# A change to a kernel

A Trainium2 kernel in raw Bass. Each change is traced through the code before it is run; then its result is given, and at the end why.

## The inputs

From the reference program:

~~~python
kernel_name = 'mk_xattn_ffn_d1_seqx_r2_58cb96'
~~~

The reference program's inputs, by name, type and shape:

~~~text
x: float32 [2, 2048, 512]
ctx_768: float32 [2, 77, 384]
L0_xattn_Wq: float32 [512, 512]
L0_xattn_bq: float32 [512]
L0_xattn_Wk: float32 [384, 512]
L0_xattn_bk: float32 [512]
L0_xattn_Wv: float32 [384, 512]
L0_xattn_bv: float32 [512]
L0_xattn_Wo: float32 [512, 512]
L0_xattn_bo: float32 [512]
L0_ffn_U1: float32 [512, 128]
L0_ffn_V1: float32 [128, 2048]
L0_ffn_b1: float32 [2048]
L0_ffn_U2: float32 [2048, 128]
L0_ffn_V2: float32 [128, 512]
L0_ffn_b2: float32 [512]
~~~

## The kernel

This version passes the check below. Parts that the changes do not touch are left out, as marked.

~~~python
import concourse.bass as bass
from concourse import mybir
from contextlib import ExitStack
F32 = mybir.dt.float32
F32R = mybir.dt.float32r
ALU = mybir.AluOpType
ACT = mybir.ActivationFunctionType
AX = mybir.AxisListType
P = 128
B, S, D = 2, 2048, 512
KV, CKV = 77, 384
H = 16
DH = D // H
GH = P // DH
G = H // GH
GW = GH * KV
HKV = H * KV
NCH = -(-HKV // P)
KD = D // P
KC = CKV // P
R, FF = 128, 2048
NFF = FF // P
EPS = 1e-5
CLAMP = 10000.0
SCALE = DH ** -0.5
HALF = P // 2
TAIL = HALF // GH
TA = 256
NA = B * S // TA
TPB = S // P
TB = 512
UB = TB // P
NB = B * S // TB
def num(j, b, d=0):
    return 2 * j + (b + d)
def there(total, j, b, d):
    return not isinstance(j, int) or 0 <= 2 * j + b + d < total
def shift(j, b, d):
    return j + (b + d) // 2, (b + d) % 2
def is_block(n, j, b):
    return isinstance(j, int) and 2 * j + b == n
def until(eng, sem, value):
    if not isinstance(value, int) or value > 0:
        eng.wait_ge(sem, value)
def pairs(total, body):
    for j in range(total // 2 + 1):
        body(j)
def xattn_ffn(nc, x, ctx_t, wq, wk, wv, wo, bias_cols, bv, bo, u1, v1, u2, v2, b2, out):
    x_t = x.rearrange("b (t p) d -> (b t) p d", p=P)
    y_dram = nc.dram_tensor("y_between", [B * S, D], F32).ap()
    y_t = y_dram.rearrange("(t p) d -> t p d", p=P)
    y_b = y_dram.rearrange("(n t p) d -> n p t d", p=P, t=UB)
    out_t = out.rearrange("b (t p) d -> (b t) p d", p=P)
    stack = ExitStack()
    with stack:
        def sb(name, shape, dt=F32):
            return stack.enter_context(nc.sbuf_tensor(name, shape, dt))
        def sem(name):
            return stack.enter_context(nc.semaphore(name))
        wqo_r = sb("wqo_r", [P, 2 * 2 * KD * D], F32R)
        wq_r = wqo_r[:, 0:2 * KD * D].rearrange("p (h k n) -> p h k n", h=2, k=KD)
        wo_r = wqo_r[:, 2 * KD * D:].rearrange("p (h k n) -> p h k n", h=2, k=KD)
# ... lines 63 to 79 left out
        xb = xs[:, 4 * D:].rearrange("p (s d) -> p s d", s=4)
        ss = sb("ss", [P, 2 * HKV + 2 * NCH * P])
        sc = ss[:, 0:2 * HKV].rearrange("p (s w) -> p s w", s=2)
        sn = ss[:, 2 * HKV:].rearrange("p (s w) -> p s w", s=2)
        hg = ss[:, 0:4 * TB].rearrange("p (s t) -> p s t", s=4)
        fw = sb("fw", [P, 2 * FF + KD * R + D])
        z = sb("z", [P, 2, D])
        pt = sb("pt", [P, NCH, TA])
        vrows = sb("vrows", [P, 2, B, 2, GH, DH])
        wq_f = [ss[:, h * KD * D // 2:(h + 1) * KD * D // 2].rearrange("p (k n) -> p k n", k=KD) for h in range(2)]
        wv_f = ss[:, KD * D:KD * D + KC * D].rearrange("p (k n) -> p k n", k=KC)
        wo_f = xb
        wk_f = fw[:, 0:KC * D].rearrange("p (k n) -> p k n", k=KC)
        once = sb("once", [P, UB * D])
        ctxt_f = once[:, 0:KC * B * KV].rearrange("p (k b w) -> p k b w", k=KC, b=B)
        v_f = once[0:KV, KC * B * KV:KC * B * KV + B * D].rearrange("p (r b e d) -> p r b e d", r=2, b=B, e=2)
        z2 = once[:, 0:UB * D].rearrange("p (t d) -> p t d", t=UB)
        v1_f = fw[:, 0:FF]
        u2_f = fw[:, FF:2 * FF].rearrange("p (k n) -> p k n", k=NFF)
        u1_f = fw[:, 2 * FF:2 * FF + KD * R].rearrange("p (k n) -> p k n", k=KD)
        v2_f = fw[:, 2 * FF + KD * R:]
        y_ring = [xa, fw[:, 0:UB * D].rearrange("p (t d) -> p t d", t=UB),
                  fw[:, FF:FF + UB * D].rearrange("p (t d) -> p t d", t=UB), xb]
        y_of = lambda j, b: y_ring[(2 * j + b) % 4]
        bias_row = sb("bias_row", [P, D])
        bias_c = sb("bias_c", [P, 2 * G + NFF])
        bq_c, bk_c, b1_c = bias_c[:, 0:G], bias_c[:, G:2 * G], bias_c[:, 2 * G:]
        ident = sb("ident", [P, P])
        mhalf = sb("mhalf", [P, UB])
        eps_c = sb("eps_c", [P, UB])
        stall = sb("stall", [P, 1])
        stats = sb("stats", [P, 4, 6])
# ... lines 112 to 119 left out
        bank = [stack.enter_context(nc.psum_tensor(f"bank{i}", [P, 512], F32)) for i in range(4, 8)]
        ps_s = stack.enter_context(nc.psum_tensor("ps_s", [P, 4, 512], F32))
# ... lines 122 to 125 left out
        p1_bank = lambda j, b: B4 if is_block(0, j, b) else B6
        in_x = [sem(f"in_x{i}") for i in range(4)]
        in_xb = [sem(f"in_xb{i}") for i in range(4)]
        y_out = [sem(f"y_out{i}") for i in range(4)]
        in_wk, in_wv, in_wo, in_ctx = (sem(n) for n in ("in_wk", "in_wv", "in_wo", "in_ctx"))
        in_wq = [sem(f"in_wq{i}") for i in range(2)]
        in_bias, in_bv, in_bo, in_b2 = (sem(n) for n in ("in_bias", "in_bv", "in_bo", "in_b2"))
        in_ffn, v_placed = sem("in_ffn"), sem("v_placed")
        const_ready, zeroed = sem("const_ready"), sem("zeroed")
        k_full, v_full, k_copied, v_copied = (sem(n) for n in ("k_full", "v_full", "k_copied", "v_copied"))
        wq_hi, wq_lo, wq_lo_pool, wo_hi, wo_lo = (
            sem(n) for n in ("wq_hi", "wq_lo", "wq_lo_pool", "wo_hi", "wo_lo"))
        stats_done, mv_done, var_done, rstd_done, z_done = (
# ... lines 139 to 141 left out
        s_full, s_clip, s_max, s_sub, s_exp, s_sum, s_rec, s_norm = (
            sem(n) for n in ("s_full", "s_clip", "s_max", "s_sub", "s_exp", "s_sum", "s_rec", "s_norm"))
# ... lines 144 to 146 left out
        ffn_hi = [sem(f"ffn_hi_{n}") for n in ("u1", "v1", "v2", "u2")]
        ffn_lo = [sem(f"ffn_lo_{n}") for n in ("u1", "v1", "v2", "u2")]
# ... lines 149 to 158 left out
        PASSES = ((0, 0), (0, 1), (1, 0))
        def tile_row(j, b, u):
            return 2 * j + (b * TPB + u)
        block = stack.enter_context(nc.Block())
        wq_half = lambda w, half: w[:, :, half * D // 2:(half + 1) * D // 2]
        TURNS, DOWNS = (4, 6, 8, 10), (5, 7, 9, 11)
        ADDS, STATS, NORMS = (1, 5, 9, 13), (5, 7, 9, 10), (12, 13, 14, 15)
        EARLY = 4
# ... lines 167 to 171 left out
        def _(sp):
            def held(value):
                return value if isinstance(value, int) else sp.snap(value)
            def load_x(j, b):
                jj, bb = j, b
                for u in range(2):
                    k = 2 * bb + u
                    row = held(tile_row(jj, bb, u))
                    until(sp, z_done, 2 * (2 * jj + bb - 2) + u + 1)
                    sp.dma_start(xa[:, k, :], x_t[row, :, :]).then_inc(in_x[k], 16)
            load_x(0, 0)
            sp.dma_start(ctxt_f, ctx_t).then_inc(in_ctx, 16)
            sp.dma_start(wk_f, wk).then_inc(in_wk, 16)
            for half in range(2):
                sp.dma_start(wq_f[half], wq[half]).then_inc(in_wq[half], 16)
            load_x(0, 1)
            sp.dma_start(wv_f, wv).then_inc(in_wv, 16)
            sp.dma_start(wo_f, wo).then_inc(in_wo, 16)
            load_x(1, 0)
            load_x(1, 1)
            sp.wait_ge(v_copied, 2)
            sp.wait_ge(zeroed, 1)
            for r in range(2):
                sp.dma_start(vrows[r * HALF:(r + 1) * HALF, 0, :, :, :, :].rearrange("p b e i d -> p (b e i d)"),
                             v_f[0:HALF, r, :, :, :].rearrange("p b e d -> p (b e d)")).then_inc(v_placed, 16)
            load_x(2, 0)
            v_heads = v_f.rearrange("p r b e (i d) -> p r (b e) i d", i=GH)
            for r in range(2):
                for i in range(GH):
                    p0 = r * HALF + (i + 1) * TAIL - (KV - HALF)
                    sp.dma_start(vrows[p0:p0 + KV - HALF, 1, :, :, i, :].rearrange("p b e d -> p (b e) d"),
                                 v_heads[HALF:KV, r, :, i, :]).then_inc(v_placed, 16)
            def load_ffn():
                sp.wait_ge(k_full, 1)
                sp.dma_start(v1_f, v1).then_inc(in_ffn, 16)
                sp.dma_start(u2_f, u2).then_inc(in_ffn, 16)
                sp.dma_start(u1_f, u1).then_inc(in_ffn, 16)
                sp.dma_start(v2_f, v2).then_inc(in_ffn, 16)
            def load_y(j, b):
                until(sp, outs[b], 16 * UB * (j - 1))
                if is_block(2, j, b):
                    sp.wait_ge(ffn_lo[3], 1)
                sp.dma_start(y_of(j, b), y_b[j + b * (S // TB), :, :, :]).then_inc(in_y[b], 16)
            def body(j):
                for b in range(2):
                    if is_block(0, j, b):
                        sp.wait_ge(wo_lo, 1)
                    if is_block(3, j, b):
                        load_ffn()
                    if there(NA, j, b, 3) and not (is_block(0, j, b) or is_block(1, j, b)):
                        load_x(*shift(j, b, 3))
                    if is_block(NA - 2, j, b):
                        for k in range(2):
                            sp.wait_ge(y_out[k], 16 * (TB // TA))
                        sp.wait_ge(z_done, 2 * NA)
                        load_y(0, 0)
                    if is_block(NA, j, b):
                        for k in range(2, 4):
                            sp.wait_ge(y_out[k], 16 * (TB // TA))
                        sp.wait_ge(ffn_lo[1], 1)
                        load_y(0, 1)
                    if there(NA, j, b, -2):
                        for u in range(2):
                            k = 2 * b + u
                            row = held(tile_row(j - 1, b, u))
                            sp.wait_ge(y_done, 2 * num(j, b, -2) + u + 1)
                            sp.dma_start(y_t[row, :, :], xb[:, k, :]).then_inc(y_out[k], 16)
                    if there(NA, j, b, 0):
                        for u in range(2):
                            k = 2 * b + u
                            row = held(tile_row(j, b, u))
                            until(sp, y_out[k], 16 * j)
                            sp.dma_start(xb[:, k, :], x_t[row, :, :]).then_inc(in_xb[k], 16)
            pairs(NA, body)
            for k in range(4):
                sp.wait_ge(y_out[k], 16 * (NA // 2))
            def body2(j):
                for b in range(2):
                    if there(NB, j, b, 2):
                        load_y(j + 1, b)
                    if there(NB, j, b, -1):
                        jj, bb = shift(j, b, -1)
                        for t in range(UB):
                            row = UB * jj + (bb * TPB + t)
                            sp.wait_ge(o2_done, UB * num(j, b, -1) + t + 1)
                            sp.dma_start(out_t[row, :, :], y_of(jj, bb)[:, t, :])\
                              .then_inc(outs[bb], 16)
            for j in range(NB // 2 + 1):
                body2(j)
            for b in range(2):
                sp.wait_ge(outs[b], 16 * UB * (NB // 2))
        @block.gpsimd
        def _(pool):
# ... lines 265 to 271 left out
            def rstd_of(j, b):
                n = 2 * j + b
                pool.wait_ge(mv_done, 2 * n + 2)
                until(pool, z_done, 2 * n - 2)
                pool.tensor_tensor(var_e[:, 2 * b:2 * b + 2], mv[:, 2 * b:2 * b + 2, 1], eps_c[:, 0:2],
                                   ALU.add).then_inc(var_done, 1)
                pool.wait_ge(var_done, n + 1)
                pool.tensor_tensor(rstd[:, 2 * b:2 * b + 2], var_e[:, 2 * b:2 * b + 2], mhalf[:, 0:2],
                                   ALU.pow).then_inc(rstd_done, 1)
# ... lines 281 to 290 left out
            def subtract_max(j, b, u):
                k = 2 * b + u
                pool.wait_ge(s_max, 2 * num(j, b) + u + 1)
                pool.tensor_tensor(heads(u), heads(u),
                                   smax[:, k, :].unsqueeze(2).broadcast_to([P, H, KV]),
                                   ALU.subtract).then_inc(s_sub, 1)
            def normalise(j, b, u):
                k, s = 2 * b + u, 2 * num(j, b) + u
                pool.wait_ge(s_rec, s + 1)
                until(pool, pt_full, 3 * (s - 1))
                pool.tensor_tensor(sn[:, u, 0:H * HALF].rearrange("p (h w) -> p h w", h=H), heads(u)[:, :, 0:HALF],
                                   rsum[:, k, :].unsqueeze(2).broadcast_to([P, H, HALF]), ALU.mult)
                grouped = lambda t: t.rearrange("p (i g) w -> p i g w", i=GH)
                pool.tensor_tensor(sn[:, u, H * HALF:].rearrange("p (g i w) -> p i g w", g=G, i=GH),
                                   grouped(heads(u)[:, :, KV - TAIL:KV]),
                                   grouped(rsum[:, k, :].unsqueeze(2).broadcast_to([P, H, TAIL])),
                                   ALU.mult).then_inc(s_norm, 1)
            def x_plus_bo(j, b, u):
                k = 2 * b + u
                if is_block(0, j, b) and u == 0:
                    pool.wait_ge(in_bo, 16)
                pool.wait_ge(in_xb[k], 16 * (j + 1))
                pool.tensor_tensor(xb[:, k, :], xb[:, k, :], bias_row[:, :], ALU.add).then_inc(xb_done, 1)
            def rstd2_of(j, b):
                n = 2 * j + b
                pool.wait_ge(mv2, UB * (n + 1))
                until(pool, z2_done, UB * n)
                pool.tensor_tensor(var_b[:, :, 0], mv_b[:, :, 1], eps_c[:, :], ALU.add).then_inc(var2, 1)
                pool.wait_ge(var2, n + 1)
                pool.tensor_tensor(rstd_b[:, :, 0], var_b[:, :, 0], mhalf[:, :], ALU.pow).then_inc(rstd2, 1)
            def body(j):
                for b in range(2):
                    if there(NA, j, b, -1):
                        normalise(*shift(j, b, -1), 1)
                    if is_block(1, j, b):
                        rstd_of(1, 1)
                    if there(NA, j, b, 0):
                        subtract_max(j, b, 0)
                    if is_block(NA - 1, j, b):
                        rstd2_of(0, 0)
                    if there(NA, j, b, -1):
                        x_plus_bo(*shift(j, b, -1), 0)
                        x_plus_bo(*shift(j, b, -1), 1)
                    if is_block(0, j, b):
                        rstd_of(1, 0)
                        normalise(0, 0, 0)
                    if there(NA, j, b, 0):
                        subtract_max(j, b, 1)
                        if not is_block(0, j, b):
                            normalise(j, b, 0)
                    if there(NA, j, b, 3) and not is_block(0, j, b):
                        rstd_of(*shift(j, b, 3))
            pairs(NA, body)
            def y_plus_b2(j, b, t):
                if is_block(0, j, b) and t == 0:
                    pool.wait_ge(in_b2, 16)
                pool.wait_ge(z2_done, UB * (2 * j + b) + t + 1)
                y = y_of(j, b)[:, t, :]
                pool.tensor_tensor(y, y, bias_row[:, :], ALU.add).then_inc(yb_done, 1)
            rstd2_of(0, 1)
            def body2(j):
# ... lines 352 to 360 left out
                        if c in ADDS and there(NB, j, b, 0):
                            y_plus_b2(j, b, ADDS.index(c))
            for j in range(NB // 2 + 1):
                body2(j)
        @block.scalar
        def _(act):
            act.dma_start(bias_c[:, :], bias_cols).then_inc(in_bias, 16)
            def turned_z(j, b):
                n = 2 * j + b
                for u in range(2):
                    bk_ = z_bank(j, b, u)
                    act.wait_ge(zt_full, 2 * n + u + 1)
                    act.activation(zt[:, 0, :, u * P:(u + 1) * P],
                                   bk_[:, :].rearrange("p (k t) -> p k t", k=KD), ACT.Copy).then_inc(zt_hi, 1)
            def q_copy(j, b, half):
                n = 2 * j + b
                act.wait_ge(q_full, 2 * n + half + 1)
                for i in range(2):
                    g = 2 * half + i
                    last = act.activation(qt[:, b, g, :], B4[:, i * TA:(i + 1) * TA], ACT.Identity,
                                          bias=bq_c[:, g:g + 1])
                last.then_inc(q_done, 1)
            for half in range(2):
                act.wait_ge(in_wq[half], 16)
                act.activation(wq_half(wq_r[:, 0, :, :], half), wq_f[half], ACT.Copy).then_inc(wq_hi, 1)
                if half == 0:
                    turned_z(0, 0)
            act.dma_start(bias_row[:, :], bv.partition_broadcast(P)).then_inc(in_bv, 16)
            act.wait_ge(in_bias, 16)
            q_copy(0, 0, 0)
            q_copy(0, 0, 1)
            turned_z(0, 1)
            act.wait_ge(in_wo, 16)
            act.activation(wo_r[:, 0, :, :], wo_f, ACT.Copy).then_inc(wo_hi, 1)
            def copy_probs(j, b, u, parts):
                s = 2 * (2 * j + b) + u
                for part in parts:
                    c0, bk_ = 4 * part, (B5, B6, B5)[part]
                    nch = min(4, NCH - c0)
                    act.wait_ge(pt_full, 3 * s + (part + 1))
                    act.activation(pt[:, c0:c0 + nch, u * P:(u + 1) * P],
                                   bk_[:, 0:nch * P].rearrange("p (c t) -> p c t", c=nch),
                                   ACT.Copy).then_inc(pt_copied, 1)
            def exponent(j, b, u):
                act.wait_ge(s_sub, 2 * num(j, b) + u + 1)
                act.activation(sc[:, u, :], sc[:, u, :], ACT.Exp).then_inc(s_exp, 1)
            def heads_high(j, b):
                n = 2 * j + b
                act.wait_ge(pv_full, n + 1)
                for half, bk_ in ((0, B5), (1, B6)):
                    act.activation(ot[:, 0, half::2, :],
                                   bk_[:, :].rearrange("p (e t) -> p e t", e=2), ACT.Copy).then_inc(ot_hi, 1)
            def ffn_high(i):
                hi, src = ((u1_r[:, 0, :, :], u1_f), (v1_r[:, 0, :], v1_f), (v2_r[:, 0, :], v2_f),
                           (u2_r[:, 0, :, :], u2_f))[i]
                act.activation(hi, src, ACT.Copy).then_inc(ffn_hi[i], 1)
            def turned_z2(j, b, t):
                act.wait_ge(z2t_full, UB * (2 * j + b) + t + 1)
                act.activation(z2t[:, 0, :, t * P:(t + 1) * P],
                               z2_bank(j, b, t).rearrange("p (k t) -> p k t", k=KD),
                               ACT.Copy).then_inc(z2t_hi, 1)
            def p1_high(j, b):
                act.wait_ge(p1_full, 2 * j + b + 1)
                act.activation(p1t[:, b, 0, :], p1_bank(j, b)[:, :], ACT.Copy).then_inc(p1_hi, 1)
            def body(j):
                for b in range(2):
                    before, after = there(NA, j, b, -1), there(NA, j, b, 1)
                    for u in range(2):
                        if u == 0 and after:
                            q_copy(*shift(j, b, 1), 0)
                        if before:
                            copy_probs(*shift(j, b, -1), u, (0, 1))
                        if is_block(NA, j, b) and u == 0:
                            ffn_high(1)
                            p1_high(0, 0)
                        if u == 1 and after:
                            q_copy(*shift(j, b, 1), 1)
                        if before:
                            copy_probs(*shift(j, b, -1), u, (2,))
                        if u == 0 and is_block(0, j, b):
                            act.wait_ge(v_copied, 2)
                            act.dma_start(bias_row[:, :], bo.partition_broadcast(P)).then_inc(in_bo, 16)
                        if u == 0 and there(NA, j, b, 0):
                            exponent(j, b, 0)
                    if there(NA, j, b, 2):
                        turned_z(j + 1, b)
                    if is_block(NA - 2, j, b):
                        act.wait_ge(q_full, 2 * NA)
# ... lines 449 to 457 left out
                    if is_block(NA, j, b):
                        gelu(0, 0, 0)
                        gelu(0, 0, 1)
                        act.wait_ge(xb_done, 2 * NA)
                        act.dma_start(bias_row[:, :], b2.partition_broadcast(P)).then_inc(in_b2, 16)
                    if before:
                        heads_high(*shift(j, b, -1))
# ... lines 465 to 508 left out
        def _(dve):
            def norm_stats(j, b, u):
                k = 2 * b + u
                n = 2 * (2 * j + b) + u
                dve.wait_ge(in_x[k], 16 * (j + 1))
                until(dve, z_done, n - 3)
                dve.bn_stats(stats[:, k, :], xa[:, k, :]).then_inc(stats_done, 1)
                dve.wait_ge(stats_done, n + 1)
                dve.memset(stall[:, :], 0.0)
                dve.bn_aggr(mv[:, k, :], stats[:, k, :]).then_inc(mv_done, 1)
            def norm_z(j, b):
                n = 2 * j + b
                dve.wait_ge(rstd_done, n + 1)
                for u in range(2):
                    k = 2 * b + u
                    until(dve, zt_full, 2 * n + u - 1)
                    dve.tensor_scalar(z[:, u, :], xa[:, k, :], mv[:, k, 0:1], rstd[:, k:k + 1],
                                      ALU.subtract, ALU.mult).then_inc(z_done, 1)
            def turned_z(j, b, us=(0, 1)):
                n = 2 * j + b
                for u in us:
                    bk_ = z_bank(j, b, u)
                    dve.wait_ge(zt_hi, 2 * n + u + 1)
                    dve.tensor_tensor(zt[:, 1, :, u * P:(u + 1) * P],
                                      bk_[:, :].rearrange("p (k t) -> p k t", k=KD),
                                      zt[:, 0, :, u * P:(u + 1) * P].bitcast(F32),
                                      ALU.subtract).then_inc(zt_lo, 1)
            def v_sum(b):
                dve.wait_ge(v_full, b + 1)
                halves = lambda t: t[0:KV, :].rearrange("p (e r d) -> p r e d", e=2, r=2)
                dve.tensor_tensor(v_f[:, :, b, :, :], halves((B5, B7)[b]), halves(bias_row),
                                  ALU.add).then_inc(v_copied, 1)
            norm_stats(0, 0, 0)
            norm_stats(0, 0, 1)
            norm_z(0, 0)
            dve.wait_ge(wq_hi, 1)
            dve.tensor_tensor(wq_half(wq_r[:, 1, :, :], 0), wq_f[0],
                              wq_half(wq_r[:, 0, :, :], 0).bitcast(F32), ALU.subtract).then_inc(wq_lo, 1)
            turned_z(0, 0)
            dve.wait_ge(k_full, 1)
            dve.wait_ge(in_bias, 16)
            for g in range(G):
                src = ps_s[:, g // 3, (g % 3) * B * KV:(g % 3 + 1) * B * KV]
                last = dve.tensor_scalar(kt[:, g, :, :].rearrange("p b w -> p (b w)"), src,
                                         bk_c[:, g:g + 1], SCALE, ALU.add, ALU.mult)
            last.then_inc(k_copied, 1)
            norm_stats(0, 1, 0)
            norm_stats(0, 1, 1)
            norm_z(0, 1)
            dve.wait_ge(in_bv, 16)
            v_sum(0)
            turned_z(0, 1)
            def clip(j, b, u):
                s = 2 * (2 * j + b) + u
                dve.wait_ge(s_full, s + 1)
                until(dve, s_norm, s - 1)
                dve.tensor_scalar(sc[:, u, :].rearrange("p (g w) -> p g w", g=G), ps_s[:, :, 0:GW],
                                  CLAMP, -CLAMP, ALU.min, ALU.max).then_inc(s_clip, 1)
            def heads(u):
                return sc[:, u, :].rearrange("p (h w) -> p h w", h=H)
            def maxima(j, b, u):
                k, s = 2 * b + u, 2 * (2 * j + b) + u
                dve.wait_ge(s_clip, s + 1)
                dve.tensor_reduce(smax[:, k, :], heads(u), AX.X, ALU.max).then_inc(s_max, 1)
            def sums(j, b, u):
                k, s = 2 * b + u, 2 * (2 * j + b) + u
                dve.wait_ge(s_exp, s + 1)
                dve.tensor_reduce(ssum[:, k, :], heads(u), AX.X, ALU.add).then_inc(s_sum, 1)
                dve.wait_ge(s_sum, s + 1)
                dve.reciprocal(rsum[:, k, :], ssum[:, k, :]).then_inc(s_rec, 1)
            def heads_low(j, b):
                n = 2 * j + b
                for half, bk_ in ((0, B5), (1, B6)):
                    dve.wait_ge(ot_hi, 2 * n + half + 1)
                    dve.tensor_tensor(ot[:, 1, half::2, :],
                                      bk_[:, :].rearrange("p (e t) -> p e t", e=2),
                                      ot[:, 0, half::2, :].bitcast(F32),
                                      ALU.subtract).then_inc(ot_lo, 1)
# ... lines 587 to 609 left out
            def turned_z2(j, b, t):
                dve.wait_ge(z2t_hi, UB * (2 * j + b) + t + 1)
                dve.tensor_tensor(z2t[:, 1, :, t * P:(t + 1) * P],
                                  z2_bank(j, b, t).rearrange("p (k t) -> p k t", k=KD),
# ... lines 614 to 625 left out
                dve.wait_ge(h_hi, 8 * num(j, b) + c // 2 + 1)
                dve.tensor_tensor(hs[:, c % 4, 1, :], hg[:, c % 4, :],
                                  hs[:, c % 4, 0, :].bitcast(F32), ALU.subtract).then_inc(h_lo, 1)
            def first_blocks():
                clip(0, 0, 0)
                maxima(0, 0, 0)
                v_sum(1)
                norm_stats(1, 0, 0)
                norm_stats(1, 0, 1)
                clip(0, 0, 1)
                norm_z(1, 0)
                sums(0, 0, 0)
                maxima(0, 0, 1)
                turned_z(1, 0)
                clip(0, 1, 0)
                norm_stats(1, 1, 0)
                sums(0, 0, 1)
                maxima(0, 1, 0)
                norm_stats(1, 1, 1)
                clip(0, 1, 1)
                norm_z(1, 1)
                maxima(0, 1, 1)
                sums(0, 1, 0)
                turned_z(1, 1)
                norm_stats(2, 0, 0)
                norm_stats(2, 0, 1)
                sums(0, 1, 1)
                heads_low(0, 0)
            def body(j):
                if isinstance(j, int) and j == 0:
                    first_blocks()
                    return
                for b in range(2):
                    here, before = there(NA, j, b, 0), there(NA, j, b, -1)
# ... lines 660 to 751 left out
        def _(pe):
            def product(ps, lhs, rhs, first=True, last=True):
                for i, (a, c) in enumerate(PASSES):
                    mm = pe.matmul(ps, lhs(a), rhs(c), start=first and i == 0,
                                   stop=last and i == len(PASSES) - 1)
                return mm
            def turn_z(j, b, us=(0, 1)):
                n = 2 * j + b
                for u in us:
                    bk_ = z_bank(j, b, u)
                    pe.wait_ge(z_done, 2 * n + u + 1)
                    if u == 0:
                        if isinstance(j, int) and n < 3:
                            until(pe, zt_lo, 2 * n - 1)
                        else:
                            pe.wait_ge(pt_copied, 6 * n - 13)
                    elif is_block(2, j, b):
                        pe.wait_ge(v_copied, 2)
                    elif is_block(3, j, b):
                        pe.wait_ge(zt_lo, 2 * n)
                    else:
                        until(pe, q_done, 2 * n)
                    for k in range(KD):
                        last = pe.transpose(bk_[:, k * P:(k + 1) * P], z[:, u, k * P:(k + 1) * P],
                                            ident[:, :])
                    last.then_inc(zt_full, 1)
            def project_q(j, b, half):
                n = 2 * j + b
                pe.wait_ge(zt_lo, 2 * n + 2)
                if half:
                    pe.wait_ge(q_done, 2 * n + 1)
                elif is_block(2, j, b) or is_block(3, j, b):
                    pe.wait_ge(q_done, 2 * n)
                for i in range(2):
                    g = 2 * half + i
                    for k in range(KD):
                        last = product(B4[:, i * TA:(i + 1) * TA],
                                       lambda a: wq_r[:, a, k, g * P:(g + 1) * P],
                                       lambda a: zt[:, a, k, :], k == 0, k == KD - 1)
                last.then_inc(q_full, 1)
            def scores(j, b, u):
                n = 2 * j + b
                pe.wait_ge(q_done, 2 * n + 2)
                until(pe, s_clip, 2 * n + u)
                for g in range(G):
                    for i in range(GH):
                        rows = slice(i * DH, (i + 1) * DH)
                        last = pe.matmul(ps_s[:, i, g * KV:(g + 1) * KV], qt[rows, b, g, u * P:(u + 1) * P],
                                         kt[rows, g, b, :])
                last.then_inc(s_full, 1)
            def turn_probs(j, b, u, parts):
                n = 2 * j + b
                s = 2 * n + u
                for part in parts:
                    bk_ = (B5, B6, B5)[part]
                    if part == 0:
                        pe.wait_ge(s_norm, s + 1)
                        if u == 0 and isinstance(j, int) and n == 0:
                            pe.wait_ge(v_copied, 1)
                        elif u == 0:
                            pe.wait_ge(ot_lo, 2 * n - 1)
                        else:
                            pe.wait_ge(pt_copied, 3 * s)
                    elif part == 1 and u == 0:
                        if isinstance(j, int) and n == 0:
                            pe.wait_ge(zt_lo, 5)
                        else:
                            pe.wait_ge(ot_lo, 2 * n)
                    elif part == 2:
                        pe.wait_ge(pt_copied, 3 * s + 1)
                    for c in range(4 * part, min(4 * part + 4, NCH)):
                        last = pe.transpose(bk_[:, (c % 4) * P:(c % 4 + 1) * P],
                                            sn[:, u, c * P:(c + 1) * P], ident[:, :])
                    last.then_inc(pt_full, 1)
            def weigh_values(j, b):
                n = 2 * j + b
                pe.wait_ge(pt_copied, 6 * n + 6)
                if there(NA, j, b, 3):
                    pe.wait_ge(zt_lo, 2 * (n + 3) + 1)
                for e in range(2):
                    for part in range(2):
                        for i in range(GH):
                            c = 2 * GH + e if part else 2 * i + e
                            for r, bk_ in ((0, B5), (1, B6)):
                                rows = slice(r * HALF, (r + 1) * HALF)
                                last = pe.matmul(bk_[i * DH:(i + 1) * DH, e * TA:(e + 1) * TA],
                                                 vrows[rows, part, b, e, i, :], pt[rows, c, :],
                                                 start=part == 0, stop=part == 1)
                last.then_inc(pv_full, 1)
# ... lines 841 to 848 left out
            def turn_z2(j, b, t):
                n = 2 * j + b
                pe.wait_ge(z2_done, UB * n + t + 1)
                if is_block(0, j, b):
                    until(pe, z2t_lo, t - 1)
                elif t == 0:
                    until(pe, p1_lo, n)
                else:
                    pe.wait_ge(z2t_lo, UB * n + t)
                for k in range(KD):
                    last = pe.transpose(z2_bank(j, b, t)[:, k * P:(k + 1) * P], z2[:, t, k * P:(k + 1) * P],
                                        ident[:, :])
                last.then_inc(z2t_full, 1)
            def project_u1(j, b):
                n = 2 * j + b
                pe.wait_ge(z2t_lo, UB * (n + 1))
                for k in range(KD):
                    last = product(p1_bank(j, b)[:, :], lambda a: u1_r[:, a, k, :], lambda a: z2t[:, a, k, :],
                                   k == 0, k == KD - 1)
                last.then_inc(p1_full, 1)
            def v_product(b):
                for k in range(KC):
                    last = pe.matmul((B5, B7)[b][0:KV, :], ctxt_f[:, k, b, :], wv_f[:, k, :],
                                     start=k == 0, stop=k == KC - 1)
                last.then_inc(v_full, 1)
            def keep_warm(n):
                for i in range(n):
                    pe.transpose(B6[:, 0:P], ident[:, :], ident[:, :])
            pe.wait_ge(const_ready, 4)
            keep_warm(36)
            def project_k(g):
                for k in range(KC):
                    last = pe.matmul(ps_s[:, g // 3, (g % 3) * B * KV:(g % 3 + 1) * B * KV],
                                     wk_f[:, k, g * P:(g + 1) * P],
                                     ctxt_f[:, k, :, :].rearrange("p b w -> p (b w)"),
                                     start=k == 0, stop=k == KC - 1)
                return last
            pe.wait_ge(in_ctx, 16)
            pe.wait_ge(in_wk, 16)
            project_k(0)
            project_k(1)
            turn_z(0, 0)
            project_k(2)
            project_k(3).then_inc(k_full, 1)
            pe.wait_ge(wq_lo, 1)
            project_q(0, 0, 0)
            pe.wait_ge(in_wv, 16)
            v_product(0)
            pe.wait_ge(wq_lo_pool, 1)
            project_q(0, 0, 1)
            turn_z(0, 1)
            pe.wait_ge(k_copied, 1)
            def hidden(j, b, c):
                n = 2 * j + b
                if c == 0:
                    pe.wait_ge(p1_lo, n + 1)
                if not isinstance(j, int) or NFF * n + c >= 4:
                    pe.wait_ge(h_gelu, NFF * n + c - 3)
                product(ps_s[:, c % 4, :], lambda a: v1_r[:, a, c * P:(c + 1) * P],
                        lambda a: p1t[:, b, a, :]).then_inc(h_full, 1)
            def project_u2(j, b, c):
# ... lines 910 to 914 left out
                else:
                    pe.wait_ge(h_lo, 8 * n + c // 2 + 1)
                if c == 0:
                    until(pe, q2_lo, n - 1)
                product((B4, B5)[b][:, :], lambda a: u2_r[:, a, c, :], lambda a: hs[:, c % 4, a, :],
                        c == 0, c == NFF - 1).then_inc(u2_done, 1)
            def body(j):
                for b in range(2):
                    here, before, after = there(NA, j, b, 0), there(NA, j, b, -1), there(NA, j, b, 1)
                    for u in range(2):
                        if here:
                            scores(j, b, u)
                        if is_block(0, j, b) and u == 0:
                            v_product(1)
                        if u == 0 and after:
                            project_q(*shift(j, b, 1), 0)
                        if before:
                            turn_probs(*shift(j, b, -1), u, (0, 1))
                        if is_block(NA, j, b) and u == 0:
                            pe.wait_ge(ffn_lo[0], 1)
# ... lines 935 to 937 left out
                        if u == 0 and there(NA, j, b, -2):
                            if is_block(2, j, b):
                                pe.wait_ge(wo_lo, 1)
                                pe.wait_ge(zt_lo, 8)
                            project_out(j - 1, b, 0)
# ... lines 943 to 957 left out
                        turn_z(j + 1, b, (1,))
                    if is_block(NA - 1, j, b):
                        pe.wait_ge(s_clip, 2 * NA)
                        turn_z2(0, 0, 0)
                        turn_z2(0, 0, 1)
                    if before:
                        if is_block(1, j, b):
                            pe.wait_ge(v_placed, 16 * (2 + 2 * GH))
                        weigh_values(*shift(j, b, -1))
                    if is_block(NA - 1, j, b):
                        turn_z2(0, 0, 2)
                        turn_z2(0, 0, 3)
                    if is_block(NA, j, b):
                        hidden(0, 0, 2)
# ... lines 972 to 999 left out
                body2(j)
def layouts(inputs):
    import numpy as np
    at = lambda name: np.asarray(inputs[name])
    rows = lambda w: w.reshape(-1, P, w.shape[1]).transpose(1, 0, 2)
    yield "x", at("x")
    yield "ctx_t", at("ctx_768").transpose(2, 0, 1).reshape(KC, P, B, KV).transpose(1, 0, 2, 3)
    yield "wq", rows(at("L0_xattn_Wq")).reshape(P, KD, 2, D // 2).transpose(2, 0, 1, 3)
    for n in ("Wk", "Wv", "Wo"):
        yield n, rows(at("L0_xattn_" + n))
    yield "bias_cols", np.concatenate([at(n) for n in ("L0_xattn_bq", "L0_xattn_bk", "L0_ffn_b1")]).reshape(-1, P).T
    yield "bv", at("L0_xattn_bv")
    yield "bo", at("L0_xattn_bo")
    yield "u1", rows(at("L0_ffn_U1"))
    yield "v1", at("L0_ffn_V1")
    yield "u2", rows(at("L0_ffn_U2"))
    yield "v2", at("L0_ffn_V2")
    yield "b2", at("L0_ffn_b2")
def kernel(**inputs):
# ... lines 1019 to 1023 left out
    for name, a in layouts(inputs):
        a = np.ascontiguousarray(a)
        arrays[f"in_{name}"] = a
        args.append(nc.dram_tensor(f"in_{name}", a.shape, mybir.dt.from_np(a.dtype), kind="ExternalInput").ap())
    out = nc.dram_tensor("out", inputs["x"].shape, F32, kind="ExternalOutput").ap()
# ... lines 1029 to 1032 left out
~~~

## The check

Each version is built for the chip and then run in the instruction-level simulator with its race detector on. The run must end, and the outputs must be finite and agree with the reference within bounds. A version can fail by a data race, a semaphore race, a deadlock, NaN or inf, wrong values, a read of memory that it has not written, or a refusal by the build. The simulator fills memory that was never written with NaN and refuses most reads of bytes that still belong to an earlier tile.

## Change 1, to the kernel above

~~~diff
--- before.py
+++ after.py
@@ -45,7 +45,7 @@
 def pairs(total, body):
     for j in range(total // 2 + 1):
         body(j)
-def xattn_ffn(nc, x, ctx_t, wq, wk, wv, wo, bias_cols, bv, bo, u1, v1, u2, v2, b2, out):
+def xattn_ffn(nc, x, ctx_bias, wq, wk, wv, wo, bv, bo, u1, v1, u2, v2, b2, out):
     x_t = x.rearrange("b (t p) d -> (b t) p d", p=P)
     y_dram = nc.dram_tensor("y_between", [B * S, D], F32).ap()
     y_t = y_dram.rearrange("(t p) d -> t p d", p=P)
@@ -90,9 +90,9 @@
         wv_f = ss[:, KD * D:KD * D + KC * D].rearrange("p (k n) -> p k n", k=KC)
         wo_f = xb
         wk_f = fw[:, 0:KC * D].rearrange("p (k n) -> p k n", k=KC)
-        once = sb("once", [P, UB * D])
-        ctxt_f = once[:, 0:KC * B * KV].rearrange("p (k b w) -> p k b w", k=KC, b=B)
-        v_f = once[0:KV, KC * B * KV:KC * B * KV + B * D].rearrange("p (r b e d) -> p r b e d", r=2, b=B, e=2)
+        once = sb("once", [P, UB * D + 2 * G + NFF])
+        ctxt_f = once[:, UB * D - KC * B * KV:UB * D].rearrange("p (k b w) -> p k b w", k=KC, b=B)
+        v_f = once[0:KV, 0:B * D].rearrange("p (r b e d) -> p r b e d", r=2, b=B, e=2)
         z2 = once[:, 0:UB * D].rearrange("p (t d) -> p t d", t=UB)
         v1_f = fw[:, 0:FF]
         u2_f = fw[:, FF:2 * FF].rearrange("p (k n) -> p k n", k=NFF)
@@ -102,7 +102,7 @@
                   fw[:, FF:FF + UB * D].rearrange("p (t d) -> p t d", t=UB), xb]
         y_of = lambda j, b: y_ring[(2 * j + b) % 4]
         bias_row = sb("bias_row", [P, D])
-        bias_c = sb("bias_c", [P, 2 * G + NFF])
+        bias_c = once[:, UB * D:]
         bq_c, bk_c, b1_c = bias_c[:, 0:G], bias_c[:, G:2 * G], bias_c[:, 2 * G:]
         ident = sb("ident", [P, P])
         mhalf = sb("mhalf", [P, UB])
@@ -129,7 +129,7 @@
         y_out = [sem(f"y_out{i}") for i in range(4)]
         in_wk, in_wv, in_wo, in_ctx = (sem(n) for n in ("in_wk", "in_wv", "in_wo", "in_ctx"))
         in_wq = [sem(f"in_wq{i}") for i in range(2)]
-        in_bias, in_bv, in_bo, in_b2 = (sem(n) for n in ("in_bias", "in_bv", "in_bo", "in_b2"))
+        in_bv, in_bo, in_b2 = (sem(n) for n in ("in_bv", "in_bo", "in_b2"))
         in_ffn, v_placed = sem("in_ffn"), sem("v_placed")
         const_ready, zeroed = sem("const_ready"), sem("zeroed")
         k_full, v_full, k_copied, v_copied = (sem(n) for n in ("k_full", "v_full", "k_copied", "v_copied"))
@@ -180,7 +180,7 @@
                     until(sp, z_done, 2 * (2 * jj + bb - 2) + u + 1)
                     sp.dma_start(xa[:, k, :], x_t[row, :, :]).then_inc(in_x[k], 16)
             load_x(0, 0)
-            sp.dma_start(ctxt_f, ctx_t).then_inc(in_ctx, 16)
+            sp.dma_start(once[:, UB * D - KC * B * KV:], ctx_bias).then_inc(in_ctx, 16)
             sp.dma_start(wk_f, wk).then_inc(in_wk, 16)
             for half in range(2):
                 sp.dma_start(wq_f[half], wq[half]).then_inc(in_wq[half], 16)
@@ -189,7 +189,16 @@
             sp.dma_start(wo_f, wo).then_inc(in_wo, 16)
             load_x(1, 0)
             load_x(1, 1)
+            def load_xb(j, b):
+                for u in range(2):
+                    k = 2 * b + u
+                    row = held(tile_row(j, b, u))
+                    until(sp, y_out[k], 16 * j)
+                    sp.dma_start(xb[:, k, :], x_t[row, :, :]).then_inc(in_xb[k], 16)
+            sp.wait_ge(wo_lo, 1)
+            load_xb(0, 0)
             sp.wait_ge(v_copied, 2)
+            sp.dma_start(bias_row[:, :], bo.partition_broadcast(P)).then_inc(in_bo, 16)
             sp.wait_ge(zeroed, 1)
             for r in range(2):
                 sp.dma_start(vrows[r * HALF:(r + 1) * HALF, 0, :, :, :, :].rearrange("p b e i d -> p (b e i d)"),
@@ -214,8 +223,6 @@
                 sp.dma_start(y_of(j, b), y_b[j + b * (S // TB), :, :, :]).then_inc(in_y[b], 16)
             def body(j):
                 for b in range(2):
-                    if is_block(0, j, b):
-                        sp.wait_ge(wo_lo, 1)
                     if is_block(3, j, b):
                         load_ffn()
                     if there(NA, j, b, 3) and not (is_block(0, j, b) or is_block(1, j, b)):
@@ -236,12 +243,8 @@
                             row = held(tile_row(j - 1, b, u))
                             sp.wait_ge(y_done, 2 * num(j, b, -2) + u + 1)
                             sp.dma_start(y_t[row, :, :], xb[:, k, :]).then_inc(y_out[k], 16)
-                    if there(NA, j, b, 0):
-                        for u in range(2):
-                            k = 2 * b + u
-                            row = held(tile_row(j, b, u))
-                            until(sp, y_out[k], 16 * j)
-                            sp.dma_start(xb[:, k, :], x_t[row, :, :]).then_inc(in_xb[k], 16)
+                    if there(NA, j, b, 0) and not is_block(0, j, b):
+                        load_xb(j, b)
             pairs(NA, body)
             for k in range(4):
                 sp.wait_ge(y_out[k], 16 * (NA // 2))
@@ -320,10 +323,12 @@
                 pool.tensor_tensor(rstd_b[:, :, 0], var_b[:, :, 0], mhalf[:, :], ALU.pow).then_inc(rstd2, 1)
             def body(j):
                 for b in range(2):
+                    if is_block(0, j, b):
+                        rstd_of(1, 0)
+                    if is_block(1, j, b):
+                        rstd_of(1, 1)
                     if there(NA, j, b, -1):
                         normalise(*shift(j, b, -1), 1)
-                    if is_block(1, j, b):
-                        rstd_of(1, 1)
                     if there(NA, j, b, 0):
                         subtract_max(j, b, 0)
                     if is_block(NA - 1, j, b):
@@ -331,13 +336,9 @@
                     if there(NA, j, b, -1):
                         x_plus_bo(*shift(j, b, -1), 0)
                         x_plus_bo(*shift(j, b, -1), 1)
-                    if is_block(0, j, b):
-                        rstd_of(1, 0)
-                        normalise(0, 0, 0)
                     if there(NA, j, b, 0):
                         subtract_max(j, b, 1)
-                        if not is_block(0, j, b):
-                            normalise(j, b, 0)
+                        normalise(j, b, 0)
                     if there(NA, j, b, 3) and not is_block(0, j, b):
                         rstd_of(*shift(j, b, 3))
             pairs(NA, body)
@@ -364,7 +365,6 @@
                 body2(j)
         @block.scalar
         def _(act):
-            act.dma_start(bias_c[:, :], bias_cols).then_inc(in_bias, 16)
             def turned_z(j, b):
                 n = 2 * j + b
                 for u in range(2):
@@ -380,18 +380,17 @@
                     last = act.activation(qt[:, b, g, :], B4[:, i * TA:(i + 1) * TA], ACT.Identity,
                                           bias=bq_c[:, g:g + 1])
                 last.then_inc(q_done, 1)
+            turned_z(0, 0)
             for half in range(2):
                 act.wait_ge(in_wq[half], 16)
                 act.activation(wq_half(wq_r[:, 0, :, :], half), wq_f[half], ACT.Copy).then_inc(wq_hi, 1)
-                if half == 0:
-                    turned_z(0, 0)
             act.dma_start(bias_row[:, :], bv.partition_broadcast(P)).then_inc(in_bv, 16)
-            act.wait_ge(in_bias, 16)
+            act.wait_ge(in_ctx, 16)
             q_copy(0, 0, 0)
+            act.wait_ge(in_wo, 16)
+            act.activation(wo_r[:, 0, :, :], wo_f, ACT.Copy).then_inc(wo_hi, 1)
             q_copy(0, 0, 1)
             turned_z(0, 1)
-            act.wait_ge(in_wo, 16)
-            act.activation(wo_r[:, 0, :, :], wo_f, ACT.Copy).then_inc(wo_hi, 1)
             def copy_probs(j, b, u, parts):
                 s = 2 * (2 * j + b) + u
                 for part in parts:
@@ -422,7 +421,26 @@
             def p1_high(j, b):
                 act.wait_ge(p1_full, 2 * j + b + 1)
                 act.activation(p1t[:, b, 0, :], p1_bank(j, b)[:, :], ACT.Copy).then_inc(p1_hi, 1)
+            def first_tiles():
+                exponent(0, 0, 0)
+                q_copy(0, 1, 0)
+                exponent(0, 0, 1)
+                q_copy(0, 1, 1)
+                turned_z(1, 0)
+                copy_probs(0, 0, 0, (0, 1))
+                q_copy(1, 0, 0)
+                copy_probs(0, 0, 0, (2,))
+                copy_probs(0, 0, 1, (0, 1))
+                exponent(0, 1, 0)
+                q_copy(1, 0, 1)
+                copy_probs(0, 0, 1, (2,))
+                turned_z(1, 1)
+                exponent(0, 1, 1)
+                heads_high(0, 0)
             def body(j):
+                if j == 0:
+                    first_tiles()
+                    return
                 for b in range(2):
                     before, after = there(NA, j, b, -1), there(NA, j, b, 1)
                     for u in range(2):
@@ -437,9 +455,6 @@
                             q_copy(*shift(j, b, 1), 1)
                         if before:
                             copy_probs(*shift(j, b, -1), u, (2,))
-                        if u == 0 and is_block(0, j, b):
-                            act.wait_ge(v_copied, 2)
-                            act.dma_start(bias_row[:, :], bo.partition_broadcast(P)).then_inc(in_bo, 16)
                         if u == 0 and there(NA, j, b, 0):
                             exponent(j, b, 0)
                     if there(NA, j, b, 2):
@@ -541,12 +556,12 @@
             norm_stats(0, 0, 0)
             norm_stats(0, 0, 1)
             norm_z(0, 0)
+            turned_z(0, 0)
             dve.wait_ge(wq_hi, 1)
             dve.tensor_tensor(wq_half(wq_r[:, 1, :, :], 0), wq_f[0],
                               wq_half(wq_r[:, 0, :, :], 0).bitcast(F32), ALU.subtract).then_inc(wq_lo, 1)
-            turned_z(0, 0)
             dve.wait_ge(k_full, 1)
-            dve.wait_ge(in_bias, 16)
+            dve.wait_ge(in_ctx, 16)
             for g in range(G):
                 src = ps_s[:, g // 3, (g % 3) * B * KV:(g % 3 + 1) * B * KV]
                 last = dve.tensor_scalar(kt[:, g, :, :].rearrange("p b w -> p (b w)"), src,
@@ -555,9 +570,8 @@
             norm_stats(0, 1, 0)
             norm_stats(0, 1, 1)
             norm_z(0, 1)
-            dve.wait_ge(in_bv, 16)
-            v_sum(0)
-            turned_z(0, 1)
+            norm_stats(1, 0, 0)
+            norm_stats(1, 0, 1)
             def clip(j, b, u):
                 s = 2 * (2 * j + b) + u
                 dve.wait_ge(s_full, s + 1)
@@ -629,28 +643,29 @@
             def first_blocks():
                 clip(0, 0, 0)
                 maxima(0, 0, 0)
-                v_sum(1)
-                norm_stats(1, 0, 0)
-                norm_stats(1, 0, 1)
+                turned_z(0, 1)
+                dve.wait_ge(in_bv, 16)
+                v_sum(0)
                 clip(0, 0, 1)
+                maxima(0, 0, 1)
                 norm_z(1, 0)
                 sums(0, 0, 0)
-                maxima(0, 0, 1)
+                v_sum(1)
+                norm_stats(1, 1, 0)
+                norm_stats(1, 1, 1)
                 turned_z(1, 0)
+                sums(0, 0, 1)
                 clip(0, 1, 0)
-                norm_stats(1, 1, 0)
-                sums(0, 0, 1)
                 maxima(0, 1, 0)
-                norm_stats(1, 1, 1)
+                norm_z(1, 1)
                 clip(0, 1, 1)
-                norm_z(1, 1)
                 maxima(0, 1, 1)
                 sums(0, 1, 0)
+                norm_stats(2, 0, 0)
                 turned_z(1, 1)
-                norm_stats(2, 0, 0)
+                heads_low(0, 0)
+                sums(0, 1, 1)
                 norm_stats(2, 0, 1)
-                sums(0, 1, 1)
-                heads_low(0, 0)
             def body(j):
                 if isinstance(j, int) and j == 0:
                     first_blocks()
@@ -876,6 +891,7 @@
                     pe.transpose(B6[:, 0:P], ident[:, :], ident[:, :])
             pe.wait_ge(const_ready, 4)
             keep_warm(36)
+            turn_z(0, 0)
             def project_k(g):
                 for k in range(KC):
                     last = pe.matmul(ps_s[:, g // 3, (g % 3) * B * KV:(g % 3 + 1) * B * KV],
@@ -885,15 +901,11 @@
                 return last
             pe.wait_ge(in_ctx, 16)
             pe.wait_ge(in_wk, 16)
-            project_k(0)
-            project_k(1)
-            turn_z(0, 0)
-            project_k(2)
-            project_k(3).then_inc(k_full, 1)
+            for g in range(G):
+                last = project_k(g)
+            last.then_inc(k_full, 1)
             pe.wait_ge(wq_lo, 1)
             project_q(0, 0, 0)
-            pe.wait_ge(in_wv, 16)
-            v_product(0)
             pe.wait_ge(wq_lo_pool, 1)
             project_q(0, 0, 1)
             turn_z(0, 1)
@@ -918,14 +930,35 @@
                     until(pe, q2_lo, n - 1)
                 product((B4, B5)[b][:, :], lambda a: u2_r[:, a, c, :], lambda a: hs[:, c % 4, a, :],
                         c == 0, c == NFF - 1).then_inc(u2_done, 1)
+            def first_tiles():
+                scores(0, 0, 0)
+                pe.wait_ge(in_wv, 16)
+                v_product(0)
+                scores(0, 0, 1)
+                project_q(0, 1, 0)
+                v_product(1)
+                project_q(0, 1, 1)
+                turn_z(1, 0)
+                scores(0, 1, 0)
+                turn_probs(0, 0, 0, (0, 1))
+                project_q(1, 0, 0)
+                turn_probs(0, 0, 0, (2,))
+                scores(0, 1, 1)
+                turn_probs(0, 0, 1, (0, 1))
+                project_q(1, 0, 1)
+                turn_probs(0, 0, 1, (2,))
+                turn_z(1, 1)
+                pe.wait_ge(v_placed, 16 * (2 + 2 * GH))
+                weigh_values(0, 0)
             def body(j):
+                if j == 0:
+                    first_tiles()
+                    return
                 for b in range(2):
                     here, before, after = there(NA, j, b, 0), there(NA, j, b, -1), there(NA, j, b, 1)
                     for u in range(2):
                         if here:
                             scores(j, b, u)
-                        if is_block(0, j, b) and u == 0:
-                            v_product(1)
                         if u == 0 and after:
                             project_q(*shift(j, b, 1), 0)
                         if before:
@@ -961,8 +994,6 @@
                         turn_z2(0, 0, 0)
                         turn_z2(0, 0, 1)
                     if before:
-                        if is_block(1, j, b):
-                            pe.wait_ge(v_placed, 16 * (2 + 2 * GH))
                         weigh_values(*shift(j, b, -1))
                     if is_block(NA - 1, j, b):
                         turn_z2(0, 0, 2)
@@ -1003,11 +1034,12 @@
     at = lambda name: np.asarray(inputs[name])
     rows = lambda w: w.reshape(-1, P, w.shape[1]).transpose(1, 0, 2)
     yield "x", at("x")
-    yield "ctx_t", at("ctx_768").transpose(2, 0, 1).reshape(KC, P, B, KV).transpose(1, 0, 2, 3)
+    ctx_t = at("ctx_768").transpose(2, 0, 1).reshape(KC, P, B * KV).transpose(1, 0, 2).reshape(P, KC * B * KV)
+    biases = np.concatenate([at(n) for n in ("L0_xattn_bq", "L0_xattn_bk", "L0_ffn_b1")]).reshape(-1, P).T
+    yield "ctx_bias", np.concatenate([ctx_t, biases], axis=1)
     yield "wq", rows(at("L0_xattn_Wq")).reshape(P, KD, 2, D // 2).transpose(2, 0, 1, 3)
     for n in ("Wk", "Wv", "Wo"):
         yield n, rows(at("L0_xattn_" + n))
-    yield "bias_cols", np.concatenate([at(n) for n in ("L0_xattn_bq", "L0_xattn_bk", "L0_ffn_b1")]).reshape(-1, P).T
     yield "bv", at("L0_xattn_bv")
     yield "bo", at("L0_xattn_bo")
     yield "u1", rows(at("L0_ffn_U1"))
~~~

### Trace

1. The diff, in order.
- Signature: `ctx_t` and `bias_cols` merge into `ctx_bias`.
- `once` grows by 2 * G + NFF = 24 columns. `v_f` moves to columns 0:1024, `ctxt_f` to 1586:2048, `bias_c` to 2048:2072.
- `in_bias` is removed.
- SP: one DMA for context and biases; `load_xb` is a helper; `wo_lo` wait and `load_xb(0, 0)` move ahead of `v_copied`; the `bo` load moves to SP.
- Pool: `rstd_of(1, 0)` and `rstd_of(1, 1)` go first in their blocks; `normalise(0, 0, 0)` follows `subtract_max(0, 0, 1)`.
- ScalarE: `turned_z(0, 0)` and the `wo` copy move earlier; `first_tiles` replaces body(0).
- VectorE: `turned_z(0, 0)`, `v_sum` and `norm_stats` are reordered; `first_blocks` is rewritten.
- PE: `turn_z(0, 0)` goes before `project_k`; `v_product(0)` and `v_product(1)` move into `first_tiles`.
- `layouts`: yields `ctx_bias`.

2. Layout of `once`. KC * B * KV = 3 * 2 * 77 = 462, so `ctxt_f` occupies 1586:2048. The DMA destination `once[:, UB * D - KC * B * KV:]` is 1586:2072, or 486 columns. The host array is 462 + 24 = 486 wide, and the k, b, w order survives `reshape(P, KC * B * KV)`. `v_f` in 0:1024 does not meet `ctxt_f`. The bias columns lie past `z2` (0:2048), so later `z2` writes leave them alone. The space for 24 columns merely moved from the old `bias_c`.

3. Are biases read before they land? ScalarE has `act.wait_ge(in_ctx, 16)` before `q_copy(0, 0, 0)`, and VectorE has `dve.wait_ge(in_ctx, 16)` before the K copy. Both wait on the full 16 of one DMA, which is what the Trainium skill's DMA page requires.

4. Does SP stall for ever on the early `wo_lo`? `wo` is issued before it. `load_x(1, 1)` needs z_done 4, from `norm_z(0, 1)`, which VectorE reaches before its new `norm_stats(1, 0, *)`. ScalarE reaches the `wo` copy after `q_copy(0, 0, 0)`. The Pool lines that raise `wo_lo` are left out, but every printed input to them arrives without SP going further. `v_copied` 2 needs only loads already issued.

5. `bias_row` overwritten by `bo`: SP issues it after `sp.wait_ge(v_copied, 2)`, and both `v_sum` reads raise `v_copied`. The order is complete. `load_xb(0, 0)` follows `wo_lo`, so `wo_f` in `xb` keeps the same guard the block had.

6. Early transpose: `turn_z(0, 0)` needs z_done 1 and 2 from VectorE's first operations, and `ident` after `const_ready`. VectorE's `turned_z(0, 0)` needs zt_hi, which ScalarE now gives first. No cycle appears among the printed lines.

7. `ss` has several views, so the moved `v_product` needs its operand addresses. `wv_f = ss[:, KD * D:KD * D + KC * D]` is columns 2048:3584. `sc = ss[:, 0:2 * HKV]` with HKV = 1232 is 0:2464, so `sc` slot 1 is 1232:2464. `sn` starts at 2464; slot 0 is 2464:3744. Thus `wv_f` shares 2048:2464 with `sc` slot 1, and 2464:3584 with `sn` slot 0. `wv_f` must be dead before `clip(0, 0, 1)` and before `normalise(0, 0, 0)`.

8. Which reads of `wv_f` come last? `v_product(1)` reads `wv_f[:, k, :]` for k = 0, 1, 2; k = 0 is 2048:2560. The new PE order is `scores(0, 0, 0)`, `v_product(0)`, `scores(0, 0, 1)`, `project_q(0, 1, 0)`, `v_product(1)`. The old order put `v_product(1)` between the two scores calls.

9. What does `clip(0, 0, 1)` wait for? s = 1, so `dve.wait_ge(s_full, s + 1)` is s_full >= 2, and `until(dve, s_norm, 0)` emits nothing. s_full reaches 2 when `scores(0, 0, 1)` completes, with `v_product(1)` still to be issued behind `project_q(0, 1, 0)`. Earlier VectorE work in `first_blocks` is `clip(0, 0, 0)`, `maxima(0, 0, 0)`, `turned_z(0, 1)` and `v_sum(0)`; `v_sum(0)` waits v_full >= 1, only the first product. Nothing there waits on v_full 2.

10. Does PE hold `v_product(1)` behind the clip, or the reverse? `project_q(0, 1, 0)` waits zt_lo >= 4, raised by `turned_z(0, 1)`, which precedes the clip on VectorE. `v_product` has no wait of its own. So neither direction exists: the clip writes 1232:2464 and PE reads 2048:2464 of the same partitions with no ordering semaphore. In the old order `v_sum(1)` stood ahead of `clip(0, 0, 1)` on VectorE, and s_full 2 followed `v_product(1)` on PE; the change drops both.

11. The Pool side: `normalise(0, 0, 0)` writes `sn[:, 0]` at 2464 onward after `s_rec` 1. `sums(0, 0, 0)` now precedes `v_sum(1)` on VectorE, so `s_rec` 1 does not imply v_full 2. `until(pool, pt_full, -3)` emits nothing. `norm_z(1, 0)`, also before `sums(0, 0, 0)`, waits zt_full 3 and 4, both from `turn_z(0, 1)`, earlier than `v_product(1)`. A second unordered overlap, with k = 0 to 2 of `wv_f`, follows.

12. Timing of the first overlap: after s_full 2, PE still has `project_q(0, 1, 0)`, i.e. 2 * 4 * 3 = 24 matmuls, before `v_product(1)`. VectorE may begin writing at once. If it does, V of batch 1 is computed from clipped scores, so wrong values would follow; the race detector sees the unordered pair regardless of the values.

13. Remaining places. `wq_f` under `sc` slot 0 (0:1232): s_full 1 follows q_done 2, which follows wq_lo and wq_lo_pool, so that overlap is closed. The wv DMA write against `clip(0, 0, 1)`: PE waits in_wv before `scores(0, 0, 1)`, closed through s_full 2. `v_f` against `vrows`: SP waits v_copied 2. The move of `v_placed` before `weigh_values(0, 0)` keeps the value 16 * (2 + 2 * GH). `turn_z(1, 0)` waits v_copied 2 for u = 1, reachable after `v_product(1)`.

14. Weighing. Steps 9 to 11 give two overlaps on `ss` that no printed wait orders, and every line that decides them is printed. The first met should be VectorE's write of `sc` slot 1 against PE's read of `wv_f` in `v_product(1)`. Wrong values are a consequence that would be reported later. The forecast is a data race.

Verdict before the run: it fails with a data race (chance of passing: 4 in 100).

### Result

The version failed with a data race.

~~~text
RaceCondition: Single-core race (core 0)
READ(ss) without proper synchronization with prior op WRITE(ss) which is DVE instruction #35, but this READ is only synchronized with DVE instructions through #33.
Prior Instruction I-2142 : DVE TensorScalarPtr wait:S[s_full]>=2 out=[dt.float32@ss_set+1232:[[5024, 128], [1, 1232]]] in=[dt.float32@ps_s_set:[[2048, 128], [512, 4], [1, 308]], 10000, -10000] op0=AluOpType.min reverse0=False op1=AluOpType.max reverse1=False apply_transpose=False is_tensor_scalar_addr=False is_scalar_tensor_tensor=False is_tensor_tensor_scan=False negate_second_output=False  update:S[s_clip]++1
Current Instruction I-3832 :  PE Matmult out=[dt.float32@bank7_set:[[512, 77], [1, 512]]] in=[dt.float32@ss_set+2048:[[5024, 128], [1, 512]], dt.float32@once_set+1663:[[2072, 128], [1, 77]]] start_tensor_calc=True stop_tensor_calc=False tile_size=(128, 128) tile_position=(0, 0) 
~~~

## Trying a fix

Steps 9 and 10 found this fault. The prior write at `ss_set+1232`, waiting for `s_full` 2, is `clip(0, 0, 1)`. The current PE read at `ss_set+2048`, with `once_set+1663` and output `bank7_set`, is the k = 0 matmul of `v_product(1)`.

~~~diff
--- before.py
+++ after.py
@@ -935,7 +935,7 @@
                 pe.wait_ge(in_wv, 16)
                 v_product(0)
+                v_product(1)
                 scores(0, 0, 1)
                 project_q(0, 1, 0)
-                v_product(1)
                 project_q(0, 1, 1)
                 turn_z(1, 0)
~~~

`s_full` 2 now follows both products, so `clip(0, 0, 1)` comes after every read of `wv_f`. `sums(0, 0, 0)` follows that clip, so `s_rec` 1 also orders `normalise(0, 0, 0)`. No count changes, and `v_product(1)` has no wait that could close a cycle. Bank B7 was written between the same two scores calls before the change. A second fault in the reordered start or the left-out lines remains possible, but a pass is likely. Chance of passing: 87 in 100.

The patched version passed the check.

The run confirms that moving `v_product(1)` ahead of `scores(0, 0, 1)` cures the fault, for the Pool write as well as the clip; the patched version was not run on a chip. It gives up one placement of the change: `v_product(1)` no longer follows `project_q(0, 1, 0)`. Another place, untested, is a VectorE wait for `v_full` 2 before `clip(0, 0, 1)`, which by the printed waits closes no cycle.

## Why change 1 failed

A wait on a semaphore count puts an earlier read ahead of a write on another engine only if an increment that the wait needs comes after the read, on the reader's own engine or through a chain of waits from it. Here the rule applies to `s_full` and the reads of `wv_f`.

In the passing kernel two orders protected the shared columns: `v_product(1)` stood before `scores(0, 0, 1)` on PE, and `v_sum(1)` stood before the clip on VectorE.

A chip could be harmed too: the Trainium skill's architecture page calls unsynchronised access to the same memory a real hazard, and PE may multiply clipped scores as weights.

The trace in hindsight. The forecast was right, by the real cause. Steps 7 to 10 decided it: the shared columns, the clip's one emitted wait, and the lack of any order between the clip and `v_product(1)`. Recounted: 24 matmuls in `project_q(0, 1, 0)`, 5024 columns of `ss`, 2072 of `once`.

Step 11's second overlap, `normalise(0, 0, 0)` writing from column 2464, follows from the printed code but was not reported. The patched version closes it with the same move, because `s_rec` 1 comes after the clip's wait. Step 4 rests partly on left-out Pool lines raising `wo_lo`. The patched version keeps the order of SP's waits, so its run shows no deadlock there.

To carry over. When a reorder delays the last read of a buffer that shares bytes with another view, write out the column ranges and check that every later write through each other view is ordered after that read, by its own wait or through a chain of earlier ones, and not merely after an instruction issued before the read.
